# Attention phase: every sixth score unit multiplies its fp32 exponentials by an fp32 copy of the values instead of using the high/low half-precision split

A Trainium2 kernel in raw Bass, reviewed for correctness before it was run.

## The reference

~~~python
import numpy as np
import jax
import jax.numpy as jnp
def _softmax(x, axis=-1):
    return jax.nn.softmax(x, axis=axis)
def _gelu(x):
    return jax.nn.gelu(x, approximate=True)
def _silu(x):
    return jax.nn.silu(x)
def _sigmoid(x):
    return jax.nn.sigmoid(x)
def _layernorm(x, axis=-1, eps=1e-05):
    m = jnp.mean(x, axis=axis, keepdims=True)
    v = jnp.var(x, axis=axis, keepdims=True)
    return (x - m) / jnp.sqrt(v + eps)
def _scatter_add(tgt, idx, src, axis=0):
    return tgt.at[idx].add(src)
def _segment_sum(src, seg, n):
    return jax.ops.segment_sum(src, seg, n)
kernel_name = 'mk_adj_ffn_d2_adj_r2_7f5fae'
def setup_inputs(seed: int=0):
    np.random.seed(seed)
    _w = jnp.asarray
    def _rec_inputs():
        import jax
        import jax.numpy as jnp
        _gk = jax.random.key(seed)
        x = -0.0005207 + 1.001 * jax.random.normal(jax.random.fold_in(_gk, 1), (4096, 128), jnp.float32)
        _w = (1.0 + jnp.arange(4096, dtype=jnp.float32)) ** (-0.5)
        _w = _w / _w.mean()
        _pij = jnp.clip(0.00195312 * _w[:, None] * _w[None, :], 0.0, 1.0)
        _a = jax.random.uniform(jax.random.fold_in(_gk, 2), (4096, 4096)) < _pij
        _a = jnp.logical_or(_a, jnp.swapaxes(_a, -1, -2))
        _a = jnp.logical_or(_a, jnp.eye(4096, dtype=bool))
        _af = _a.astype(jnp.float32)
        _af = _af * jax.random.uniform(jax.random.fold_in(_gk, 3), (4096, 4096), jnp.float32, 0.05, 2.05)
        adj = _af
        return (x, adj)
    x, adj = _rec_inputs()
    def _L0_gnn_setup():
        import jax, jax.numpy as jnp
        import numpy as np
        N = 4096
        D = 128
        CUTOFF = 1.0
        MU = 1.0
        SIGMA = 0.5
        def sensitivity(r, mu, sigma):
            return jnp.exp(-(1.0 / r - 1.0 / mu) ** 2 / (2.0 * sigma * sigma))
        key = jax.random.key(seed)
        k_z, k_d, k_w = jax.random.split(key, 3)
        z = jax.random.normal(k_z, (N, D), dtype=jnp.float32)
        dist_matrix = jax.random.uniform(k_d, (N, N), dtype=jnp.float32) * 2.0 + 0.05
        W = jax.random.normal(k_w, (D, D), dtype=jnp.float32)
        B = jnp.zeros((D,), dtype=jnp.float32)
        return {'z': z, 'dist_matrix': dist_matrix, 'W': W, 'B': B}
    _L0_gnn_all = _L0_gnn_setup()
    _L0_gnn_in = {k: v for k, v in _L0_gnn_all.items() if k in ('W', 'B')}
    del _L0_gnn_all
    def _L0_ffn_setup():
        import jax, jax.numpy as jnp
        import numpy as np
        B, T, D, H, L = (16, 2048, 128, 128, 2)
        def _lstm(x, W_ih, W_hh, b_ih, b_hh):
            x_proj = jnp.einsum('btd,gd->btg', x, W_ih) + b_ih + b_hh
            h0 = jnp.zeros((x.shape[0], W_hh.shape[1]), x.dtype)
            c0 = jnp.zeros_like(h0)
            def step(carry, xp):
                h, c = carry
                gates = xp + h @ W_hh.T
                i, f, g, o = jnp.split(gates, 4, axis=-1)
                c = jax.nn.sigmoid(f) * c + jax.nn.sigmoid(i) * jnp.tanh(g)
                h = jax.nn.sigmoid(o) * jnp.tanh(c)
                return ((h, c), h)
            _, hs = jax.lax.scan(step, (h0, c0), jnp.swapaxes(x_proj, 0, 1))
            return jnp.swapaxes(hs, 0, 1)
        key = jax.random.key(seed)
        ks = jax.random.split(key, 9)
        s = 1.0 / np.sqrt(H)
        u = lambda k, shape: jax.random.uniform(k, shape, jnp.float32, -s, s)
        return {'x': jax.random.normal(ks[0], (B, T, D), jnp.float32), 'W_ih': u(ks[1], (4 * H, D)), 'W_hh': u(ks[2], (4 * H, H)), 'b_ih': u(ks[3], (4 * H,)), 'b_hh': u(ks[4], (4 * H,)), 'W_lin': u(ks[5], (L, H)), 'b_lin': u(ks[6], (L,)), 'fw_att': jnp.full((1, H), 0.001, jnp.float32), 'bw_att': jnp.full((1, H), 0.001, jnp.float32)}
    _L0_ffn_all = _L0_ffn_setup()
    _L0_ffn_in = {k: v for k, v in _L0_ffn_all.items() if k in ('W_ih', 'W_hh', 'b_ih', 'b_hh', 'W_lin', 'b_lin', 'fw_att', 'bw_att')}
    del _L0_ffn_all
    def _L1_gnn_setup():
        import jax, jax.numpy as jnp
        import numpy as np
        N, F, OUT = (4096, 128, 128)
        key = jax.random.key(seed)
        k1, k2, k3, k4 = jax.random.split(key, 4)
        features = jax.random.normal(k1, (N, F), dtype=jnp.float32)
        adj = jax.random.uniform(k2, (N, N), dtype=jnp.float32)
        gain = float(np.sqrt(2.0))
        b_n = gain * np.sqrt(6.0 / (F + F))
        neigh_W = jax.random.uniform(k3, (F, F), dtype=jnp.float32, minval=-b_n, maxval=b_n)
        b_l = gain * np.sqrt(6.0 / (2 * F + OUT))
        lin_W = jax.random.uniform(k4, (OUT, 2 * F), dtype=jnp.float32, minval=-b_l, maxval=b_l)
        return {'features': features, 'adj': adj, 'neigh_W': neigh_W, 'lin_W': lin_W}
    _L1_gnn_all = _L1_gnn_setup()
    _L1_gnn_in = {k: v for k, v in _L1_gnn_all.items() if k in ('neigh_W', 'lin_W')}
    del _L1_gnn_all
    def _L1_ffn_setup():
        import jax, jax.numpy as jnp
        import numpy as np
        B, T, C = (64, 192, 128)
        NH, NKV = (4, 2)
        HD = C // NH
        NREP = NH // NKV
        NE, TOPK = (8, 2)
        HID = int(8 / 3 * C)
        EPS_RMS = 1e-06
        def _rope_tables(t_len):
            inv_freq = 1.0 / 10000.0 ** (np.arange(0, HD, 2, dtype=np.float32) / HD)
            t = np.arange(t_len, dtype=np.float32)
            freqs = np.outer(t, inv_freq)
            emb = np.concatenate([freqs, freqs], axis=-1)
            return (jnp.asarray(np.cos(emb)), jnp.asarray(np.sin(emb)))
        def _rotate_half(x):
            h = x.shape[-1] // 2
            return jnp.concatenate([-x[..., h:], x[..., :h]], axis=-1)
        def _rmsnorm(v, w):
            return v * jax.lax.rsqrt(jnp.mean(v * v, axis=-1, keepdims=True) + EPS_RMS) * w
        key = jax.random.key(seed)
        ks = jax.random.split(key, 10)
        s = lambda k, shape: jax.random.normal(k, shape, jnp.float32) * 0.02
        return {'x': jax.random.normal(ks[0], (B, T, C), jnp.float32), 'ln1_w': jnp.ones((C,), jnp.float32), 'ln2_w': jnp.ones((C,), jnp.float32), 'wq': s(ks[1], (NH * HD, C)), 'wk': s(ks[2], (NKV * HD, C)), 'wv': s(ks[3], (NKV * HD, C)), 'wo': s(ks[4], (C, C)), 'router_w': s(ks[5], (NE, C)), 'w1': s(ks[6], (NE, HID, C)), 'w2': s(ks[7], (NE, C, HID)), 'w3': s(ks[8], (NE, HID, C))}
    _L1_ffn_all = _L1_ffn_setup()
    _L1_ffn_in = {k: v for k, v in _L1_ffn_all.items() if k in ('ln1_w', 'ln2_w', 'wq', 'wk', 'wv', 'wo', 'router_w', 'w1', 'w2', 'w3')}
    del _L1_ffn_all
    return {'x': x, 'adj': adj, 'L0_gnn_W': _L0_gnn_in['W'], 'L0_gnn_B': _L0_gnn_in['B'], 'L0_ffn_W_ih': _L0_ffn_in['W_ih'], 'L0_ffn_W_hh': _L0_ffn_in['W_hh'], 'L0_ffn_b_ih': _L0_ffn_in['b_ih'], 'L0_ffn_b_hh': _L0_ffn_in['b_hh'], 'L0_ffn_W_lin': _L0_ffn_in['W_lin'], 'L0_ffn_b_lin': _L0_ffn_in['b_lin'], 'L0_ffn_fw_att': _L0_ffn_in['fw_att'], 'L0_ffn_bw_att': _L0_ffn_in['bw_att'], 'L1_gnn_neigh_W': _L1_gnn_in['neigh_W'], 'L1_gnn_lin_W': _L1_gnn_in['lin_W'], 'L1_ffn_ln1_w': _L1_ffn_in['ln1_w'], 'L1_ffn_ln2_w': _L1_ffn_in['ln2_w'], 'L1_ffn_wq': _L1_ffn_in['wq'], 'L1_ffn_wk': _L1_ffn_in['wk'], 'L1_ffn_wv': _L1_ffn_in['wv'], 'L1_ffn_wo': _L1_ffn_in['wo'], 'L1_ffn_router_w': _L1_ffn_in['router_w'], 'L1_ffn_w1': _L1_ffn_in['w1'], 'L1_ffn_w2': _L1_ffn_in['w2'], 'L1_ffn_w3': _L1_ffn_in['w3']}
def reference(x, adj, L0_gnn_W, L0_gnn_B, L0_ffn_W_ih, L0_ffn_W_hh, L0_ffn_b_ih, L0_ffn_b_hh, L0_ffn_W_lin, L0_ffn_b_lin, L0_ffn_fw_att, L0_ffn_bw_att, L1_gnn_neigh_W, L1_gnn_lin_W, L1_ffn_ln1_w, L1_ffn_ln2_w, L1_ffn_wq, L1_ffn_wk, L1_ffn_wv, L1_ffn_wo, L1_ffn_router_w, L1_ffn_w1, L1_ffn_w2, L1_ffn_w3):
    import jax
    import jax.numpy as jnp
    def _L0_gnn_ref(z, dist_matrix, W, B):
        import jax, jax.numpy as jnp
        import numpy as np
        N = 4096
        D = 128
        CUTOFF = 1.0
        MU = 1.0
        SIGMA = 0.5
        def sensitivity(r, mu, sigma):
            return jnp.exp(-(1.0 / r - 1.0 / mu) ** 2 / (2.0 * sigma * sigma))
        msg = z @ W + B
        sens = sensitivity(dist_matrix, MU, SIGMA)
        weights = jnp.where(dist_matrix < CUTOFF, sens, 0.0)
        return weights @ msg
    def _L0_ffn_ref(x, W_ih, W_hh, b_ih, b_hh, W_lin, b_lin, fw_att, bw_att):
        import jax, jax.numpy as jnp
        import numpy as np
        B, T, D, H, L = (16, 2048, 128, 128, 2)
        def _lstm(x, W_ih, W_hh, b_ih, b_hh):
            x_proj = jnp.einsum('btd,gd->btg', x, W_ih) + b_ih + b_hh
            h0 = jnp.zeros((x.shape[0], W_hh.shape[1]), x.dtype)
            c0 = jnp.zeros_like(h0)
            def step(carry, xp):
                h, c = carry
                gates = xp + h @ W_hh.T
                i, f, g, o = jnp.split(gates, 4, axis=-1)
                c = jax.nn.sigmoid(f) * c + jax.nn.sigmoid(i) * jnp.tanh(g)
                h = jax.nn.sigmoid(o) * jnp.tanh(c)
                return ((h, c), h)
            _, hs = jax.lax.scan(step, (h0, c0), jnp.swapaxes(x_proj, 0, 1))
            return jnp.swapaxes(hs, 0, 1)
        lstm_out = _lstm(x, W_ih, W_hh, b_ih, b_hh)
        logits = jnp.einsum('bth,lh->btl', lstm_out, W_lin) + b_lin
        g = jax.lax.stop_gradient(jnp.argmax(logits, axis=-1).astype(lstm_out.dtype))[..., None]
        w = g * lstm_out
        inc = jnp.cumsum(w, axis=1)
        prefix = inc - w
        suffix = inc[:, -1:, :] - inc
        return 2.0 * lstm_out + prefix * fw_att + suffix * bw_att
    def _L1_gnn_ref(features, adj, neigh_W, lin_W):
        import jax, jax.numpy as jnp
        import numpy as np
        N, F, OUT = (4096, 128, 128)
        h = features @ neigh_W.T
        deg = adj.sum(axis=1, keepdims=True) + 1.0
        h = adj @ h / deg
        z = jnp.concatenate([features, h], axis=-1) @ lin_W.T
        return z
    def _L1_ffn_ref(x, ln1_w, ln2_w, wq, wk, wv, wo, router_w, w1, w2, w3):
        import jax, jax.numpy as jnp
        import numpy as np
        B, T, C = (64, 192, 128)
        NH, NKV = (4, 2)
        HD = C // NH
        NREP = NH // NKV
        NE, TOPK = (8, 2)
        HID = int(8 / 3 * C)
        EPS_RMS = 1e-06
        def _rope_tables(t_len):
            inv_freq = 1.0 / 10000.0 ** (np.arange(0, HD, 2, dtype=np.float32) / HD)
            t = np.arange(t_len, dtype=np.float32)
            freqs = np.outer(t, inv_freq)
            emb = np.concatenate([freqs, freqs], axis=-1)
            return (jnp.asarray(np.cos(emb)), jnp.asarray(np.sin(emb)))
        def _rotate_half(x):
            h = x.shape[-1] // 2
            return jnp.concatenate([-x[..., h:], x[..., :h]], axis=-1)
        def _rmsnorm(v, w):
            return v * jax.lax.rsqrt(jnp.mean(v * v, axis=-1, keepdims=True) + EPS_RMS) * w
        Bx, Tx, Cx = x.shape
        h = _rmsnorm(x, ln1_w)
        q = (h @ wq.T).reshape(Bx, Tx, NH, HD).transpose(0, 2, 1, 3)
        k = (h @ wk.T).reshape(Bx, Tx, NKV, HD).transpose(0, 2, 1, 3)
        v = (h @ wv.T).reshape(Bx, Tx, NKV, HD).transpose(0, 2, 1, 3)
        cos, sin = _rope_tables(Tx)
        cos, sin = (cos[None, None], sin[None, None])
        q = q * cos + _rotate_half(q) * sin
        k = k * cos + _rotate_half(k) * sin
        k = jnp.repeat(k, NREP, axis=1)
        v = jnp.repeat(v, NREP, axis=1)
        scores = jnp.einsum('bhtd,bhsd->bhts', q, k) / jnp.sqrt(jnp.float32(HD))
        causal = jnp.tril(jnp.ones((Tx, Tx), dtype=bool))
        scores = jnp.where(causal[None, None], scores, jnp.float32(-1e+30))
        att = jax.nn.softmax(scores, axis=-1)
        y = jnp.einsum('bhts,bhsd->bhtd', att, v).transpose(0, 2, 1, 3).reshape(Bx, Tx, Cx)
        x = x + y @ wo.T
        flat = _rmsnorm(x, ln2_w).reshape(-1, Cx)
        probs = jax.nn.softmax(flat @ router_w.T, axis=-1)
        tp, ti = jax.lax.top_k(probs, TOPK)
        tp = tp / (jnp.sum(tp, axis=-1, keepdims=True) + 1e-09)
        weights = jnp.sum(tp[..., None] * jax.nn.one_hot(ti, NE, dtype=flat.dtype), axis=1)
        out = jnp.zeros_like(flat)
        for e in range(NE):
            hh = jax.nn.silu(flat @ w1[e].T) * (flat @ w3[e].T)
            out = out + weights[:, e:e + 1] * (hh @ w2[e].T)
        return x + out.reshape(Bx, Tx, Cx)
    x = x + _L0_gnn_ref(_layernorm(x, axis=-1), adj, L0_gnn_W, L0_gnn_B)
    x = x + _L0_ffn_ref(_layernorm(x, axis=-1)[None], L0_ffn_W_ih, L0_ffn_W_hh, L0_ffn_b_ih, L0_ffn_b_hh, L0_ffn_W_lin, L0_ffn_b_lin, L0_ffn_fw_att, L0_ffn_bw_att)[0]
    x = x + _L1_gnn_ref(_layernorm(x, axis=-1), adj, L1_gnn_neigh_W, L1_gnn_lin_W)
    x = x + _L1_ffn_ref(_layernorm(x, axis=-1)[None], L1_ffn_ln1_w, L1_ffn_ln2_w, L1_ffn_wq, L1_ffn_wk, L1_ffn_wv, L1_ffn_wo, L1_ffn_router_w, L1_ffn_w1, L1_ffn_w2, L1_ffn_w3)[0]
    return x
_drawn_inputs = setup_inputs
def setup_inputs(seed=0):
    import zlib
    import numpy as np
    out = dict(_drawn_inputs(seed))
    spreads = {'L0_gnn_B': (0.0, 0.323),
     'L0_ffn_fw_att': (0.0010000000474974513, 0.6),
     'L0_ffn_bw_att': (0.0010000000474974513, 0.6),
     'L1_ffn_ln1_w': (1.0, 0.6),
     'L1_ffn_ln2_w': (1.0, 0.6)}
    factors = {'L0_ffn_W_ih': 3.372,
     'L0_ffn_W_hh': 8.0,
     'L0_ffn_b_ih': 8.0,
     'L0_ffn_b_hh': 8.0,
     'L0_ffn_W_lin': 8.0,
     'L0_ffn_b_lin': 8.0,
     'L1_ffn_wq': 8.0,
     'L1_ffn_wk': 8.0,
     'L1_ffn_wv': 8.0,
     'L1_ffn_wo': 8.0,
     'L1_ffn_router_w': 8.0,
     'L1_ffn_w1': 8.0,
     'L1_ffn_w2': 8.0,
     'L1_ffn_w3': 8.0}
    for name, (base, spread) in spreads.items():
        noise = np.random.default_rng([zlib.crc32(name.encode()), seed]).standard_normal(out[name].shape)
        drawn = base * np.exp(spread * noise) if base else spread * noise
        out[name] = jnp.asarray(drawn.astype(out[name].dtype))
    for name, factor in factors.items():
        out[name] = (out[name] * factor).astype(out[name].dtype)
    return out
~~~

## The kernel before

This version passed the check below.

Parts that the change does not touch are left out, as marked.

~~~python
import concourse.bass as bass
from concourse import mybir
from contextlib import ExitStack
import numpy as np
F32 = mybir.dt.float32
BF16 = mybir.dt.bfloat16
F16 = mybir.dt.float16
I32 = mybir.dt.int32
ACT = mybir.ActivationFunctionType
ALU = mybir.AluOpType
AX = mybir.AxisListType
RMAX = bass.bass_isa.ReduceOp.max
P = 128
N = 4096
NT = N // P
G = 512
NG = N // G
TPG = G // P
NHEAD, NKV, HD = 4, 2, 32
NE, HID = 8, 341
TINY = 1e-12
ROUTE_SCALE = 2.0 ** 12
VW = 3 * HD + 1
HCH = [(0, 128), (128, 128), (256, HID - 256)]
class Steps:
    def __init__(self, eng, sem, start=0):
        self.eng, self.sem, self.start, self.n = eng, sem, start, 0
    def mark(self, ins):
        self.n += 1
        ins.then_inc(self.sem, 1)
# ... lines 31 to 35 left out
class Phase:
# ... lines 37 to 44 left out
    def sb(self, name, shape, dt=F32):
        return self.stack.enter_context(self.nc.sbuf_tensor(f"{self.name}_{name}", shape, dt))
    def ps(self, name, shape, dt=F32):
        return self.stack.enter_context(self.nc.psum_tensor(f"{self.name}_{name}", shape, dt))
    def sem(self, name):
        s = self.nc.alloc_semaphore(f"{self.name}_{name}")
# ... lines 51 to 86 left out
def normalise(nc, name, T, src, dst, dst_t, rms_weight=None, eps=1e-5, tiles=NT):
    with Phase(nc, name) as ph:
# ... lines 89 to 99 left out
        def _(dve):
# ... lines 101 to 120 left out
            for t in range(tiles):
                if rms_weight is None:
                    nc.vector.tensor_scalar(dst[:, t, :], src[:, t, :], mv[:, t, 0:1], inv[:, t:t + 1],
                                            ALU.subtract, ALU.mult).then_inc(rows_ready, 1)
                else:
                    nc.vector.scalar_tensor_tensor(out=dst[:, t, :], in0=src[:, t, :], scalar=inv[:, t:t + 1],
# ... lines 127 to 153 left out
def project_rows(nc, name, src_t, weight, dst, bias=None):
    with Phase(nc, name) as ph:
# ... lines 156 to 159 left out
        def _(pe):
            for g in range(NG):
                if g >= 2:
                    pe.wait_ge(stored, g - 1)
                for k in range(TPG):
                    t = TPG * g + k
                    last = nc.tensor.matmul(pp[g % 2][:, k, :], src_t[:, t * P:(t + 1) * P], weight[:, :],
                                            start=True, stop=True)
                last.then_inc(multiplied, 1)
        @block.vector
        def _(dve):
            for g in range(NG):
                dve.wait_ge(multiplied, g + 1)
                o = dst[:, TPG * g:TPG * (g + 1), :]
                if bias is None:
# ... lines 175 to 179 left out
LEAD = 4
# ... lines 181 to 183 left out
def neighbour_product(nc, T):
    SB = 4
    NP = NT // SB
    NR = 4
    with Phase(nc, "gnn") as ph:
# ... lines 189 to 200 left out
        def _(sp):
            for u, (g, p) in enumerate(units):
                if u >= NR:
                    sp.wait_ge(multiplied, u - NR + 1)
                    sp.wait_ge(ring_added, u - NR + 1)
                src = T.D["adj"][g * TPG:(g + 1) * TPG, :, p * SB * P:(p + 1) * SB * P]
# ... lines 207 to 209 left out
        def _(pe):
# ... lines 211 to 218 left out
            for u, (g, p) in enumerate(units):
# ... lines 220 to 222 left out
                for s in range(SB):
                    last = nc.tensor.matmul(acc[g % 2][:, :], T.h[:, p * SB + s, :], ring[:, u % NR, :, s, :],
                                            start=(p == 0 and s == 0), stop=(p == NP - 1 and s == SB - 1))
                last.then_inc(multiplied, 1)
                if p == 2 and g >= 1:
                    count(g - 1)
            count(NG - 1)
        @block.scalar
        def _(act):
            for g in range(NG):
                act.wait_ge(multiplied, (g + 1) * NP)
                nc.scalar.copy(T.agg_t[:, g * G:(g + 1) * G], acc[g % 2][:, :]).then_inc(copied, 1)
        @block.vector
# ... lines 236 to 257 left out
QUAD = 4
PERIOD = 16
PIECE = 52
NPIECE = 10
LAG = 13 * PERIOD
GATES = [0, 1, 2, 3]
FIRST_GUESS = float(0x5F3759DF)
def lstm(nc, T):
    NQ = NT * NT // QUAD
    QPT = NT // QUAD
    NRING = 4
    NH = 4
    HALF = G // 2
    with Phase(nc, "lstm") as ph:
# ... lines 272 to 328 left out
        def _(pe):
# ... lines 330 to 335 left out
            def step(n):
                t, i = divmod(n, P)
                def part(w, g, k):
                    o = gate_o[t % 2][:, i:i + 1] if g == 3 else gates[t % 2][:, i, g:g + 1]
                    return nc.tensor.matmul(o, wrec[:, w, g, :], h_parts[:, (n - 1) % NH, k:k + 1], start=False,
                                            stop=True, skip_group_check=True)
                pe.wait_ge(high_ready, n + 1)
                for w in range(2):
                    for g in range(3):
                        part(w, g, 0)
                for w in range(2):
                    part(w, 3, 0)
                pe.wait_ge(low_ready, n + 1)
                part(0, 0, 1)
                part(0, 1, 1)
                part(0, 2, 1).then_inc(gates_ready, 1)
                part(0, 3, 1).then_inc(gate_o_ready, 1)
            def beside(v):
                q, r = quad_at(v, 2), v % PERIOD
                if q is not None and r < QUAD:
# ... lines 356 to 360 left out
                    nc.tensor.matmul(acc[t % 2][:, :], wt[:, q % 2, r, :], T.msg[:, (q % QPT) * QUAD + r, :],
                                     start=first, stop=True, skip_group_check=True).then_inc(multiplied, 1)
                t = tile_at(v, 11, 15)
                if t is not None:
# ... lines 365 to 434 left out
        def _(dve):
# ... lines 436 to 445 left out
            nc.vector.tensor_reduce(largest[:, 0:1], wtmp[:, :, :], AX.XY, ALU.max,
                                    apply_absolute_value=True).then_inc(largest_ready, 1)
            dve.wait_ge(largest_of_all, 1)
            s.done(nc.vector.tensor_scalar(scale[:, 0:1].bitcast(I32), largest[:, 1:2].bitcast(I32), 0x7F800000, None,
# ... lines 450 to 460 left out
            nc.vector.memset(tanhs[:, 3:4], 0.0).then_inc(c_kept, 1)
            nc.vector.memset(h_parts[:, NH - 1, 0:1], 0.0).then_inc(high_ready, 1)
            nc.vector.memset(h_parts[:, NH - 1, 1:2], 0.0).then_inc(low_ready, 1)
            def step(n):
                dve.wait_ge(tanhs_ready, n + 1)
# ... lines 466 to 470 left out
                nc.vector.scalar_tensor_tensor(out=h_parts[:, n % NH, 0:1], in0=tanh_o[:, :], scalar=1.0,
                                               in1=tanh_c, op0=ALU.add, op1=ALU.mult).then_inc(high_ready, 1)
                nc.vector.scalar_tensor_tensor(out=T.hid_t[:, n:n + 1], in0=tanh_o[:, :], scalar=1.0,
                                               in1=tanh_c, op0=ALU.add, op1=ALU.mult).then_inc(full_ready, 1)
                dve.wait_ge(full_ready, n + 1)
                dve.wait_ge(high_ready, n + 2)
                nc.vector.tensor_tensor(h_parts[:, n % NH, 1:2], T.hid_t[:, n:n + 1], h_parts[:, n % NH, 0:1],
                                        ALU.subtract).then_inc(low_ready, 1)
                dve.wait_ge(c_ready, n + 1)
                nc.vector.tensor_scalar(tanhs[:, 3:4], c_twice, 0.5, None, ALU.mult).then_inc(c_kept, 1)
            def beside(v):
                r = v % PERIOD
                q = quad_at(v, 0)
                if q is not None and r < NPIECE:
                    c = slice(r * PIECE, min((r + 1) * PIECE, G)) if r != NPIECE - 1 else slice(r * PIECE, G)
                    dve.wait_ge(dist_ready, 2 * q + 1 if c.stop <= HALF else 2 * q + 2)
                    if r == 0 and q >= 2:
                        dve.wait_ge(sq_ready, 2 * (q - 1))
                    nc.vector.reciprocal(rec[:, q % 2, c], dist[:, q % 3, c]).then_inc(rec_ready, 1)
                q = quad_at(v, 1)
                if q is not None and NPIECE <= r < NPIECE + QUAD:
# ... lines 492 to 494 left out
                    if q >= 2:
                        dve.wait_ge(multiplied, QUAD * (q - 2) + j + 1)
                    nc.vector.scalar_tensor_tensor(out=wt[:, q % 2, j, :], in0=dist[:, q % 3, c], scalar=1.0,
                                                   in1=sens[:, q % 2, c], op0=ALU.is_lt,
                                                   op1=ALU.mult).then_inc(wt_ready, 1)
                t = tile_at(v, 9, 14)
                if t is not None:
                    dve.wait_ge(multiplied, (t + 1) * NT)
                    nc.vector.tensor_tensor(T.x[:, t, :], T.x[:, t, :], acc[t % 2][:, :], ALU.add).then_inc(x_added, 1)
                t = tile_at(v, 9, 15)
# ... lines 505 to 644 left out
def combine_neighbours(nc, T):
    with Phase(nc, "combine") as ph:
# ... lines 647 to 655 left out
        def _(pe):
            pe.wait_ge(loaded, 16)
            for g in range(NG):
                if g >= 2:
                    pe.wait_ge(added, g - 1)
                for k in range(TPG):
                    c = slice((TPG * g + k) * P, (TPG * g + k + 1) * P)
                    nc.tensor.matmul(own[g % 2][:, k, :], T.xn_t[:, c], lin[:, 0, :], start=True, stop=True)
                    last = nc.tensor.matmul(nb[g % 2][:, k, :], T.agg_t[:, c], lin[:, 1, :], start=True, stop=True)
                last.then_inc(multiplied, 1)
        @block.vector
        def _(dve):
            for g in range(NG):
                dve.wait_ge(multiplied, g + 1)
                for k in range(TPG):
                    t = TPG * g + k
# ... lines 672 to 678 left out
def split_heads(nc, T):
    NQ, NK = NHEAD * HD, NKV * HD
    with Phase(nc, "heads") as ph:
# ... lines 682 to 709 left out
        PLACED = 16 * 3 * (NHEAD + NKV)
# ... lines 711 to 749 left out
        def _(pe):
            pe.wait_ge(wv_loaded, 16)
            pe.wait_ge(weights_ready, 2)
            for g in range(NG):
# ... lines 754 to 756 left out
                nc.tensor.matmul(q_plain[g % 2][:, :], wqk[:, 0:NQ], x, start=True, stop=True)
                nc.tensor.matmul(q_turned[g % 2][:, :], wqk[:, NQ:2 * NQ], x, start=True, stop=True).then_inc(q_projected, 1)
                if g >= 2:
                    pe.wait_ge(v_stored, g - 1)
# ... lines 761 to 766 left out
                nc.tensor.matmul(k_plain[:, :], wqk[:, 2 * NQ:2 * NQ + NK], x, start=True, stop=True)
                nc.tensor.matmul(k_turned[:, :], wqk[:, 2 * NQ + NK:], x, start=True, stop=True).then_inc(k_projected, 1)
        @block.vector
        def _(dve):
# ... lines 771 to 775 left out
            nc.vector.tensor_reduce(largest[:, 1:2], raw[:, 2 * NQ:2 * NQ + NK], AX.X, ALU.max,
                                    apply_absolute_value=True).then_inc(largest_ready, 1)
            dve.wait_ge(ln_loaded, 16)
            s.mark(nc.vector.tensor_reduce(largest_ln[:, :], ln[:, :], AX.X, ALU.max, apply_absolute_value=True))
# ... lines 780 to 814 left out
            def lows(g):
                b = g % 2
                dve.wait_ge(v_ready, g + 1)
                nc.vector.tensor_copy(T.v[:, TPG * g:TPG * (g + 1), :, :],
                                      vp[b][:, :, :].rearrange("p t (k d) -> p t k d", k=NKV)).then_inc(v_stored, 1)
                if g >= 2:
                    dve.wait_ge(placed[b], PLACED * (g // 2))
                dve.wait_ge(q_high_ready, g + 1)
                nc.vector.tensor_tensor(q_low[b][:, :], q[b][:, :], q_high[b][:, :], ALU.subtract).then_inc(q_low_ready, 1)
                dve.wait_ge(k_high_ready, g + 1)
                nc.vector.tensor_tensor(k_low[b][:, :], k[b][:, :], k_high[b][:, :], ALU.subtract).then_inc(k_low_ready, 1)
            for g in range(NG):
                turn(g)
# ... lines 828 to 831 left out
        def _(pool):
            pool.wait_ge(largest_ready, 1)
            nc.gpsimd.partition_all_reduce(largest_of_all[:, :], largest[:, :], P, RMAX).then_inc(all_ready, 1)
            nc.gpsimd.memset(T.v_parts[:, :, :, VW - 1:VW], 1.0).then_inc(ones_ready, 1)
            for g in range(NG):
                b = g % 2
# ... lines 838 to 851 left out
MAX_UNIT = 2.0 ** 15
def row_maxima(nc, T):
    K = 3 * HD
    with Phase(nc, "maxima") as ph:
# ... lines 856 to 868 left out
        def _(pe):
# ... lines 870 to 878 left out
            for u, (g, k, h, c) in enumerate(units):
# ... lines 880 to 884 left out
                for j in range(min(2, g + 1 - 2 * c)):
                    s = 2 * c + j
                    o = sc[u % 3][:, j, :]
                    last = nc.tensor.matmul(o, T.qs[h][0:K, t * P:(t + 1) * P], T.ks[h // 2][0:K, s * G:(s + 1) * G],
                                            start=True, stop=(s != g))
                    if s == g:
                        last = nc.tensor.matmul(o, T.ident16[:, :], T.future_keys[:, k, :], start=False, stop=True)
                last.then_inc(scored, 1)
            flatten(NG - 1)
        @block.vector
        def _(dve):
            for u, (g, k, h, c) in enumerate(units):
                w = min(2, g + 1 - 2 * c)
                t = g * TPG + k
                if h == 0 and c == 0 and t >= 2:
                    dve.wait_ge(neg_ready, t - 1)
                dve.wait_ge(scored, u + 1)
                nc.vector.reduce_max(part[:, k % 2, h, c:c + 1], sc[u % 3][:, 0:w, :].rearrange("p a s -> p (a s)"),
                                     AX.X).then_inc(reduced, 1)
                if h == NHEAD - 1 and c == g // 2:
                    dve.wait_ge(reduced, tiles_done[t])
                    if t >= 2:
                        dve.wait_ge(halves_ready, t - 1)
                    nc.vector.tensor_reduce(neg[:, k % 2, :], part[:, k % 2, :, 0:g // 2 + 1], AX.X, ALU.max,
                                            negate=True).then_inc(neg_ready, 1)
                    dve.wait_ge(neg_ready, t + 1)
                    if g >= 2:
                        dve.wait_ge(flat_ready, g - 1)
                    nc.vector.tensor_scalar(halves[g % 2][:, k, :, 0], neg[:, k % 2, :], 1 / MAX_UNIT, None,
                                            ALU.mult).then_inc(high_ready, 1)
                    dve.wait_ge(high_ready, t + 1)
                    nc.vector.scalar_tensor_tensor(out=halves[g % 2][:, k, :, 1], in0=neg[:, k % 2, :],
                                                   scalar=1 / MAX_UNIT, in1=halves[g % 2][:, k, :, 0],
                                                   op0=ALU.mult, op1=ALU.subtract).then_inc(halves_ready, 1)
        @block.gpsimd
        def _(pool):
            def part(i):
                return T.v_parts[:, :, :, i * HD:(i + 1) * HD]
            s = Steps(pool, split)
            s.done(nc.gpsimd.tensor_copy(part(0), T.v[:, :, :, :]))
            s.done(nc.gpsimd.tensor_tensor(T.v[:, :, :, :], T.v[:, :, :, :], part(0), ALU.subtract))
            s.done(nc.gpsimd.tensor_copy(part(1), T.v[:, :, :, :]))
            s.done(nc.gpsimd.tensor_tensor(part(2), T.v[:, :, :, :], part(1), ALU.subtract))
        @block.scalar
        def _(act):
            for g in range(NG):
                act.wait_ge(flat_ready, g + 1)
                for h in range(NHEAD):
                    last = nc.scalar.copy(T.qs[h][3 * HD:3 * HD + 2, g * G:(g + 1) * G], flat[:, h, :])
                last.then_inc(placed, 1)
def attend(nc, T):
    PROB_SHIFT = 8.0
    K = 3 * HD + 2
    NB = 4
    BEHIND = 4
    with Phase(nc, "attend") as ph:
        sc = [ph.ps(f"sc{i}", [P, 2, G]) for i in range(2)]
        heads = [ph.ps(f"heads{h}", [VW, G]) for h in range(NHEAD)]
        exp32 = [T.xn_t[:, i * 2 * G:(i + 1) * 2 * G].rearrange("p (k q) -> p k q", k=2) for i in range(NB)]
        high = [ph.sb(f"high{i}", [P, 2, G], F16) for i in range(NB)]
        low = [ph.sb(f"low{i}", [P, 2, G], F16) for i in range(NB)]
        ot = ph.sb("ot", [VW, NHEAD, G])
        wo = ph.sb("wo", [VW, NHEAD, P + 1])
        inv = ph.sb("inv", [P, 2, NHEAD])
        loaded, wo_zeroed, wo_one = ph.sem("loaded"), ph.sem("wo_zeroed"), ph.sem("wo_one")
        scored, exps_ready, multiplied = ph.sem("scored"), ph.sem("exps_ready"), ph.sem("multiplied")
        high_ready, low_ready = ph.sem("high_ready"), ph.sem("low_ready")
        heads_out, projected = ph.sem("heads_out"), ph.sem("projected")
        inv_ready, head_added, added = ph.sem("inv_ready"), ph.sem("head_added"), ph.sem("added")
        block = ph.block()
        units = [(g, 2 * pair, h) for g in range(NG) for pair in range(2 * (g + 1)) for h in range(NHEAD)]
        first_of = [units.index((g, 0, 0)) for g in range(NG)] + [len(units)]
        def queries(u):
            g, tile, h = units[u]
            return slice(2 * P if tile == TPG * g + 2 else 0, G)
        def after(u, n):
            for g in range(NG - 1):
                if u == first_of[g + 1] + n:
                    return g
            return None
        @block.sync
        def _(sp):
            sp.wait_ge(wo_zeroed, 1)
            for part in range(3):
                sp.dma_start(wo[part * HD:(part + 1) * HD, :, 0:P],
                             T.D["wo"].rearrange("(h d) o -> d h o", d=HD)).then_inc(loaded, 16)
        @block.tensor
        def _(pe):
            def score(u):
                g, tile, h = units[u]
                c = queries(u)
                if u >= 2:
                    pe.wait_ge(exps_ready, u - 1)
                for k in range(2):
                    o = sc[u % 2][:, k, c]
                    last = nc.tensor.matmul(o, T.ks[h // 2][0:K, (tile + k) * P:(tile + k + 1) * P],
                                            T.qs[h][0:K, g * G + c.start:(g + 1) * G],
                                            start=True, stop=(tile < TPG * g))
                    if tile >= TPG * g:
                        last = nc.tensor.matmul(o, T.ident16[:, :], T.past_queries[:, tile - TPG * g + k, c],
                                                start=False, stop=True)
                last.then_inc(scored, 1)
            def multiply(u):
                g, tile, h = units[u]
                c = queries(u)
                if u == first_of[g] and g >= 1:
                    pe.wait_ge(heads_out, NHEAD * g)
                pe.wait_ge(low_ready, u + 1)
                for k in range(2):
                    values = T.v_parts[:, tile + k, h // 2, :]
                    for part in (high, low):
                        last = nc.tensor.matmul(heads[h][:, c], values, part[u % NB][:, k, c],
                                                start=(tile == 0 and k == 0 and part is high),
                                                stop=True, skip_group_check=True)
                last.then_inc(multiplied, 1)
            def project(g, k):
                if g * TPG + k >= 2:
                    pe.wait_ge(added, g * TPG + k - 1)
                for h in range(NHEAD):
                    o = sc[k % 2][:, h // 2, (h % 2) * (P + 1):(h % 2 + 1) * (P + 1)]
                    last = nc.tensor.matmul(o, ot[:, h, k * P:(k + 1) * P], wo[:, h, :], start=True, stop=True)
                last.then_inc(projected, 1)
            pe.wait_ge(loaded, 3 * 16)
            pe.wait_ge(wo_one, 1)
            for u in range(len(units)):
                for k in range(TPG):
                    g = after(u, BEHIND + 2 + k // 2 * 2)
                    if g is not None:
                        if k % 2 == 0:
                            pe.wait_ge(heads_out, NHEAD * (g + 1))
                            pe.wait_ge(exps_ready, u)
                        project(g, k)
                for k in range(TPG):
                    g = after(u, BEHIND + 2 + k)
                    if g is not None:
                        pe.wait_ge(added, TPG * g + k + 1)
                score(u)
                if u >= BEHIND:
                    multiply(u - BEHIND)
            for u in range(len(units) - BEHIND, len(units)):
                multiply(u)
            pe.wait_ge(heads_out, NHEAD * NG)
            for k in range(TPG):
                project(NG - 1, k)
        @block.scalar
        def _(act):
            unit = act.alloc_register("score_unit")
            act.reg_load(unit, T.score_unit[0:1, 0:1].bitcast(I32))
            def heads_away(g):
                act.wait_ge(multiplied, first_of[g + 1])
                if g >= 1:
                    act.wait_ge(projected, TPG * g)
                for h in range(NHEAD):
                    nc.scalar.copy(ot[:, h, :], heads[h][:, :]).then_inc(heads_out, 1)
            for u in range(len(units)):
                c = queries(u)
                act.wait_ge(scored, u + 1)
                if u >= NB:
                    act.wait_ge(low_ready, u - NB + 1)
                exp = nc.scalar.activation(exp32[u % NB][:, :, c], sc[u % 2][:, :, c], ACT.Exp, bias=PROB_SHIFT,
                                           scale=unit)
                if u % 2:
                    if u >= NB:
                        act.wait_ge(multiplied, u - NB + 1)
                    exp = nc.scalar.activation(high[u % NB][:, :, c], sc[u % 2][:, :, c], ACT.Exp, bias=PROB_SHIFT,
                                               scale=unit)
                exp.then_inc(exps_ready, 1)
                g = after(u, BEHIND - 1)
                if g is not None:
                    heads_away(g)
            heads_away(NG - 1)
        @block.gpsimd
        def _(pool):
            nc.gpsimd.memset(wo[:, :, :], 0.0).then_inc(wo_zeroed, 1)
            pool.wait_ge(wo_zeroed, 1)
            nc.gpsimd.memset(wo[VW - 1:VW, :, P:P + 1], 1.0).then_inc(wo_one, 1)
        @block.vector
        def _(dve):
            def add_tile(g, k):
                t = TPG * g + k
                dve.wait_ge(projected, t + 1)
                s2 = sc[k % 2][:, :, 0:2 * (P + 1)].rearrange("p a (b c) -> p a b c", b=2)
                if t >= 2:
                    dve.wait_ge(added, t - 1)
                nc.vector.reciprocal(inv[:, k % 2, :].rearrange("p (a b) -> p a b", a=2),
                                     s2[:, :, :, P]).then_inc(inv_ready, 1)
                dve.wait_ge(inv_ready, t + 1)
                for h in range(NHEAD):
                    ins = nc.vector.scalar_tensor_tensor(out=T.xn[:, t, :], in0=s2[:, h // 2, h % 2, 0:P],
                                                         scalar=inv[:, k % 2, h:h + 1], in1=T.xn[:, t, :],
                                                         op0=ALU.mult, op1=ALU.add)
                    if h < NHEAD - 1:
                        ins.then_inc(head_added, 1)
                        dve.wait_ge(head_added, (NHEAD - 1) * t + h + 1)
                ins.then_inc(added, 1)
            for u in range(len(units)):
                c = queries(u)
                dve.wait_ge(exps_ready, u + 1)
                if u >= NB:
                    dve.wait_ge(multiplied, u - NB + 1)
                if u % 2 == 0:
                    nc.vector.tensor_copy(high[u % NB][:, :, c], exp32[u % NB][:, :, c]).then_inc(high_ready, 1)
                    dve.wait_ge(high_ready, u // 2 + 1)
                nc.vector.tensor_tensor(low[u % NB][:, :, c], exp32[u % NB][:, :, c], high[u % NB][:, :, c],
                                        ALU.subtract).then_inc(low_ready, 1)
                for n in range(2):
                    g = after(u, 2 + 2 * n)
                    if g is not None:
                        add_tile(g, 2 * n)
                        add_tile(g, 2 * n + 1)
            for k in range(TPG):
                add_tile(NG - 1, k)
def route(nc, T):
    with Phase(nc, "route") as ph:
        rw = ph.sb("rw", [P, NE])
        e = ph.sb("e", [P, NT, NE])
        neg = ph.sb("neg", [P, NT])
        logits = ph.sb("logits", [P, NT, NE])
        top = ph.sb("top", [P, NT, 8])
        idx = ph.sb("idx", [P, NT, 8], mybir.dt.uint32)
        best = ph.sb("best", [P, 2, NT])
        number = ph.sb("number", [P, NE])
        s1 = ph.sb("s1", [P, NT])
        hot = ph.sb("hot", [P, 2, NT, NE])
        high16 = ph.sb("high16", [P, NT, NE], F16)
        parts = ph.sb("parts", [P, NT, 2, NE])
        lp = ph.ps("lp", [P, NT, NE])
        back = [ph.ps(f"back{i}", [2 * NE, G]) for i in range(2)]
        loaded, multiplied, less_max_ready, exps_ready = (ph.sem(n) for n in ("loaded", "multiplied", "less_max_ready", "exps_ready"))
        route_zeroed, w1_loaded, w3_loaded, w2_loaded = (ph.sem(n) for n in ("route_zeroed", "w1_loaded", "w3_loaded", "w2_loaded"))
        weights_ready, transposed, copied, chain = (ph.sem(n) for n in ("weights_ready", "transposed", "copied", "chain"))
# ... lines 1116 to 1126 left out
        def _(pe):
            pe.wait_ge(loaded, 16)
            for t in range(NT):
                last = nc.tensor.matmul(lp[:, t, :], T.xn_t[:, t * P:(t + 1) * P], rw[:, :], start=True, stop=True)
            last.then_inc(multiplied, 1)
            pe.wait_ge(weights_ready, 1)
            for g in range(NG):
# ... lines 1134 to 1141 left out
        def _(act):
            act.wait_ge(less_max_ready, 1)
            nc.scalar.activation(e[:, :, :], logits[:, :, :], ACT.Exp).then_inc(exps_ready, 1)
            for g in range(NG):
                act.wait_ge(transposed, g + 1)
# ... lines 1147 to 1149 left out
        def _(dve):
# ... lines 1151 to 1157 left out
            for j, (w, w_loaded) in enumerate(((T.w1, w1_loaded), (T.w3, w3_loaded))):
                dve.wait_ge(w_loaded, 16)
                s.mark(nc.vector.tensor_reduce(T.largest[:, 1 + j:2 + j], w[:, :, :], AX.XY, ALU.max,
                                               apply_absolute_value=True))
            dve.wait_ge(multiplied, 1)
            s.done(nc.vector.tensor_copy(logits[:, :, :], lp[:, :, :]))
            s.done(nc.vector.tensor_reduce(neg[:, :], logits[:, :, :], AX.X, ALU.max, negate=True))
            nc.vector.tensor_tensor(logits[:, :, :], logits[:, :, :], wide(neg[:, :]), ALU.add).then_inc(less_max_ready, 1)
            dve.wait_ge(exps_ready, 1)
            s.done(nc.vector.tensor_reduce(s1[:, :], e[:, :, :], AX.X, ALU.add))
            s.done(nc.vector.reciprocal(s1[:, :], s1[:, :]))
# ... lines 1169 to 1193 left out
            nc.vector.scalar_tensor_tensor(out=parts[:, :, 1, :], in0=hot[:, 0, :, :], scalar=ROUTE_SCALE,
                                           in1=high16[:, :, :], op0=ALU.mult, op1=ALU.subtract).then_inc(weights_ready, 1)
def experts(nc, T, out):
    NC = len(HCH)
    FIRST_AND_OTHERS = (slice(0, 1), slice(1, NE))
    with Phase(nc, "experts") as ph:
# ... lines 1200 to 1230 left out
        def _(pe):
# ... lines 1232 to 1234 left out
            def ups(g, b, e):
                pe.wait_ge(weight_ready, LEAD + g * NE + e)
                nc.tensor.matmul(spread[:, :], sel[:, e, :], T.route_t[:, bass.ds(g * G, G)],
                                 start=True, stop=True).then_inc(spread_ready, 1)
                if e == 0:
                    pe.wait_ge(f_low, LEAD + g + 1)
# ... lines 1241 to 1304 left out
        def _(dve):
# ... lines 1306 to 1318 left out
            def low_of_f(g, b):
                dve.wait_ge(f_high, LEAD + g + 1)
                nc.vector.scalar_tensor_tensor(out=f[b][:, 1, :], in0=T.xn_t[:, bass.ds(g * G, G)], scalar=scale[:, 0:1],
                                               in1=f[b][:, 0, :], op0=ALU.mult, op1=ALU.subtract).then_inc(f_low, 1)
            def add_group(g):
                o = T.x[:, bass.ds(g * TPG, TPG), :].rearrange("p t c -> p (t c)")
# ... lines 1325 to 1330 left out
            for n, which in enumerate(FIRST_AND_OTHERS):
                for j, w in enumerate((T.w1, T.w3)):
                    dve.wait_ge(w_high, 2 * n + j + 1)
                    nc.vector.scalar_tensor_tensor(out=w13[:, j, 1, which, :], in0=w[:, which, :], scalar=scale[:, 1:2],
                                                   in1=w13[:, j, 0, which, :], op0=ALU.mult,
                                                   op1=ALU.subtract).then_inc(w_low, 1)
            with dve.Fori(0, NG // 2) as gg:
                for b in range(2):
# ... lines 1339 to 1406 left out
def program(nc, D, out):
    T = Tensors()
    Phase.used.clear()
    with ExitStack() as ctx:
        def sb(name, shape, dt=F32):
            return ctx.enter_context(nc.sbuf_tensor(name, shape, dt))
# ... lines 1413 to 1419 left out
        with ExitStack() as first:
            ctx_first = first.enter_context
            T.gnn_w = ctx_first(nc.sbuf_tensor("gnn_w", [P, P], F32))
            T.gnn_b = ctx_first(nc.sbuf_tensor("gnn_b", [P, P], F32))
            T.wih = ctx_first(nc.sbuf_tensor("wih", [P, 4 * P], F32))
            T.whh = ctx_first(nc.sbuf_tensor("whh", [P, 4 * P], F32))
            T.bias_rows = ctx_first(nc.sbuf_tensor("bias_rows", [P, 2, 4 * P], F32))
            T.msg = ctx_first(nc.sbuf_tensor("msg", [P, NT, P], F32))
# ... lines 1428 to 1430 left out
            T.hid_t = ctx_first(nc.sbuf_tensor("hid_t", [P, N], F32))
            lstm(nc, T)
            add_sequence_sums(nc, T)
        with ExitStack() as second:
            def sb2(name, shape, dt=F32):
                return second.enter_context(nc.sbuf_tensor(name, shape, dt))
            T.h = sb2("h", [P, NT, P])
            T.agg_t = sb2("agg_t", [P, N])
            T.deg = sb2("deg", [P, NT])
            T.neigh_w = sb2("neigh_w", [P, P])
            load(nc, "neigh", (T.neigh_w[:, :], D["neigh_w"]))
            normalise(nc, "norm2", T, T.x, T.xn, T.xn_t)
            project_rows(nc, "neigh", T.xn_t, T.neigh_w, T.h)
            neighbour_product(nc, T)
            combine_neighbours(nc, T)
        clear_semaphores(nc)
        normalise(nc, "norm3", T, T.x, T.xn, None)
        with ExitStack() as third:
            def sb3(name, shape, dt=F32):
                return third.enter_context(nc.sbuf_tensor(name, shape, dt))
            with ExitStack() as fourth:
                T.h1 = fourth.enter_context(nc.sbuf_tensor("h1", [P, NT, P], F32))
                T.ln_w = fourth.enter_context(nc.sbuf_tensor("ln_w", [P, P], F32))
                load(nc, "ln1", (T.ln_w[:, :], D["ln1"].broadcast_to([P, P])))
                normalise(nc, "rms1", T, T.xn, T.h1, T.xn_t, rms_weight=T.ln_w, eps=1e-6)
            T.qs = [sb3(f"qs{h}", [P, N], F16) for h in range(NHEAD)]
            T.ks = [sb3(f"ks{h}", [P, N], F16) for h in range(NKV)]
            T.score_unit = sb3("score_unit", [P, 1])
            T.v_parts = sb3("v_parts", [P, NT, NKV, VW], BF16)
            T.ident16 = sb3("ident16", [P, P], F16)
            T.past_queries = sb3("past_queries", [P, TPG, G], BF16)
            with ExitStack() as till_attend:
                T.v = till_attend.enter_context(nc.sbuf_tensor("v", [P, NT, NKV, HD], F32))
                split_heads(nc, T)
                T.future_keys = till_attend.enter_context(nc.sbuf_tensor("future_keys", [P, TPG, G], BF16))
                make_masks(nc, T)
                row_maxima(nc, T)
            attend(nc, T)
        with ExitStack() as fifth:
            T.route_t = fifth.enter_context(nc.sbuf_tensor("route_t", [P, N], F16))
            T.w1, T.w3 = (fifth.enter_context(nc.sbuf_tensor(n, [P, NE, HID], F32)) for n in ("w1", "w3"))
            T.w2 = fifth.enter_context(nc.sbuf_tensor("w2", [P, NE, len(HCH), P], F32))
            T.largest = fifth.enter_context(nc.sbuf_tensor("largest", [P, 3], F32))
            with ExitStack() as sixth:
                T.h2 = sixth.enter_context(nc.sbuf_tensor("h2", [P, NT, P], F32))
                T.ln_w = sixth.enter_context(nc.sbuf_tensor("ln_w2", [P, P], F32))
                load(nc, "ln2", (T.ln_w[:, :], D["ln2"].broadcast_to([P, P])))
                normalise(nc, "rms2", T, T.xn, T.h2, T.xn_t, rms_weight=T.ln_w, eps=1e-6)
            route(nc, T)
            experts(nc, T, out)
def rope_tables():
    inv = 1.0 / 10000.0 ** (np.arange(0, HD, 2, dtype=np.float32) / HD)
    freqs = np.outer(np.arange(N, dtype=np.float32), inv)
    emb = np.concatenate([freqs, freqs], axis=-1)
    cos, sin = np.cos(emb).T, np.sin(emb).T
    sign = np.where(np.arange(HD) < HD // 2, -1.0, 1.0).astype(np.float32)[:, None]
    return np.tile(cos, (P // HD, 1)), np.tile(sin * sign, (P // HD, 1))
def adjacency_blocks(adj):
    return np.ascontiguousarray(adj.reshape(NT, P, NT, P).transpose(0, 3, 2, 1)).reshape(NT, P, NT * P)
def layouts(inputs):
    a = {k: np.asarray(v) for k, v in inputs.items()}
    t = lambda w: np.ascontiguousarray(np.swapaxes(w, -1, -2))
    row = lambda w: np.ascontiguousarray(w.reshape(1, -1))
    cos, sin = rope_tables()
    heads = np.concatenate([a["L1_ffn_wq"], a["L1_ffn_wk"]]).reshape(NHEAD + NKV, HD, P)
    swapped = np.concatenate([heads[:, HD // 2:], heads[:, :HD // 2]], axis=1)
    wqk = np.concatenate([heads[:NHEAD], swapped[:NHEAD], heads[NHEAD:], swapped[NHEAD:]])
# ... lines 1498 to 1509 left out
def kernel(**inputs):
# ... lines 1511 to 1514 left out
    D = {k: nc.dram_tensor(f"in_{k}", v.shape, mybir.dt.from_np(v.dtype), kind="ExternalInput").ap()
         for k, v in arrays.items()}
    out = nc.dram_tensor("out", [N, P], F32, kind="ExternalOutput").ap()
# ... lines 1518 to 1521 left out
~~~

## The change

The attention loop splits each unit's fp32 exponentials into two fp16 parts and multiplies both by a three-part bf16 copy of the values, which loads the Vector and Scalar engines. The change makes every sixth unit "whole": its fp32 exponentials go straight into an fp32 matmul against a new tensor `T.v_whole`, so the split is skipped for that unit. `T.v_whole` keeps the column layout of `v_parts` (values, zeros, a column of ones), so both kinds of unit accumulate into the same PSUM heads. The waits on `low_ready` are recounted with `halved`, and reuse of a whole unit's `exp32` slot waits on `multiplied`.

~~~diff
--- before.py
+++ after.py
@@ -920,8 +920,11 @@
         def _(pool):
             def part(i):
                 return T.v_parts[:, :, :, i * HD:(i + 1) * HD]
             s = Steps(pool, split)
+            s.mark(nc.gpsimd.tensor_copy(T.v_whole[:, :, :, 0:HD], T.v[:, :, :, :]))
+            s.mark(nc.gpsimd.memset(T.v_whole[:, :, :, HD:VW - 1], 0.0))
+            s.mark(nc.gpsimd.memset(T.v_whole[:, :, :, VW - 1:VW], 1.0))
             s.done(nc.gpsimd.tensor_copy(part(0), T.v[:, :, :, :]))
             s.done(nc.gpsimd.tensor_tensor(T.v[:, :, :, :], T.v[:, :, :, :], part(0), ALU.subtract))
             s.done(nc.gpsimd.tensor_copy(part(1), T.v[:, :, :, :]))
             s.done(nc.gpsimd.tensor_tensor(part(2), T.v[:, :, :, :], part(1), ALU.subtract))
@@ -936,8 +939,9 @@
     PROB_SHIFT = 8.0
     K = 3 * HD + 2
     NB = 4
     BEHIND = 4
+    WHOLE = 6
     with Phase(nc, "attend") as ph:
         sc = [ph.ps(f"sc{i}", [P, 2, G]) for i in range(2)]
         heads = [ph.ps(f"heads{h}", [VW, G]) for h in range(NHEAD)]
         exp32 = [T.xn_t[:, i * 2 * G:(i + 1) * 2 * G].rearrange("p (k q) -> p k q", k=2) for i in range(NB)]
@@ -956,8 +960,12 @@
         first_of = [units.index((g, 0, 0)) for g in range(NG)] + [len(units)]
         def queries(u):
             g, tile, h = units[u]
             return slice(2 * P if tile == TPG * g + 2 else 0, G)
+        def whole(u):
+            return u % WHOLE == WHOLE - 1
+        def halved(u):
+            return u - u // WHOLE
         def after(u, n):
             for g in range(NG - 1):
                 if u == first_of[g + 1] + n:
                     return g
@@ -988,9 +996,16 @@
                 g, tile, h = units[u]
                 c = queries(u)
                 if u == first_of[g] and g >= 1:
                     pe.wait_ge(heads_out, NHEAD * g)
-                pe.wait_ge(low_ready, u + 1)
+                if whole(u):
+                    pe.wait_ge(exps_ready, u + 1)
+                    for k in range(2):
+                        last = nc.tensor.matmul(heads[h][:, c], T.v_whole[:, tile + k, h // 2, :], exp32[u % NB][:, k, c],
+                                                start=False, stop=True, skip_group_check=True)
+                    last.then_inc(multiplied, 1)
+                    return
+                pe.wait_ge(low_ready, halved(u + 1))
                 for k in range(2):
                     values = T.v_parts[:, tile + k, h // 2, :]
                     for part in (high, low):
                         last = nc.tensor.matmul(heads[h][:, c], values, part[u % NB][:, k, c],
@@ -1039,12 +1054,15 @@
             for u in range(len(units)):
                 c = queries(u)
                 act.wait_ge(scored, u + 1)
                 if u >= NB:
-                    act.wait_ge(low_ready, u - NB + 1)
+                    if whole(u - NB):
+                        act.wait_ge(multiplied, u - NB + 1)
+                    else:
+                        act.wait_ge(low_ready, halved(u - NB + 1))
                 exp = nc.scalar.activation(exp32[u % NB][:, :, c], sc[u % 2][:, :, c], ACT.Exp, bias=PROB_SHIFT,
                                            scale=unit)
-                if u % 2:
+                if u % 2 and not whole(u):
                     if u >= NB:
                         act.wait_ge(multiplied, u - NB + 1)
                     exp = nc.scalar.activation(high[u % NB][:, :, c], sc[u % 2][:, :, c], ACT.Exp, bias=PROB_SHIFT,
                                                scale=unit)
@@ -1078,16 +1096,17 @@
                         dve.wait_ge(head_added, (NHEAD - 1) * t + h + 1)
                 ins.then_inc(added, 1)
             for u in range(len(units)):
                 c = queries(u)
-                dve.wait_ge(exps_ready, u + 1)
-                if u >= NB:
-                    dve.wait_ge(multiplied, u - NB + 1)
-                if u % 2 == 0:
-                    nc.vector.tensor_copy(high[u % NB][:, :, c], exp32[u % NB][:, :, c]).then_inc(high_ready, 1)
-                    dve.wait_ge(high_ready, u // 2 + 1)
-                nc.vector.tensor_tensor(low[u % NB][:, :, c], exp32[u % NB][:, :, c], high[u % NB][:, :, c],
-                                        ALU.subtract).then_inc(low_ready, 1)
+                if not whole(u):
+                    dve.wait_ge(exps_ready, u + 1)
+                    if u >= NB:
+                        dve.wait_ge(multiplied, u - NB + 1)
+                    if u % 2 == 0:
+                        nc.vector.tensor_copy(high[u % NB][:, :, c], exp32[u % NB][:, :, c]).then_inc(high_ready, 1)
+                        dve.wait_ge(high_ready, u // 2 + 1)
+                    nc.vector.tensor_tensor(low[u % NB][:, :, c], exp32[u % NB][:, :, c], high[u % NB][:, :, c],
+                                            ALU.subtract).then_inc(low_ready, 1)
                 for n in range(2):
                     g = after(u, 2 + 2 * n)
                     if g is not None:
                         add_tile(g, 2 * n)
@@ -1456,8 +1475,9 @@
             T.qs = [sb3(f"qs{h}", [P, N], F16) for h in range(NHEAD)]
             T.ks = [sb3(f"ks{h}", [P, N], F16) for h in range(NKV)]
             T.score_unit = sb3("score_unit", [P, 1])
             T.v_parts = sb3("v_parts", [P, NT, NKV, VW], BF16)
+            T.v_whole = sb3("v_whole", [P, NT, NKV, VW])
             T.ident16 = sb3("ident16", [P, P], F16)
             T.past_queries = sb3("past_queries", [P, TPG, G], BF16)
             with ExitStack() as till_attend:
                 T.v = till_attend.enter_context(nc.sbuf_tensor("v", [P, NT, NKV, HD], F32))
~~~

## The check

The check is the build for the chip, then a run in the instruction-level simulator with its race detector on. The run must end, and the outputs must be finite and agree with the reference within bounds. The ways it can end:

A. it passes
B. a data race: two accesses to the same memory (SBUF, PSUM or DRAM) that nothing orders, a PSUM bank conflict among them
C. a semaphore race: a wait that different increments can meet, or an increment or clear that is not ordered with a wait and can change what the wait sees
D. deadlock or hang: instructions wait on each other for ever, whether the build finds the cycle, the simulator stops, or the run times out
E. NaN or inf turns up in an output or on the way
F. wrong values: finite, but they differ from the reference by more than the check allows
G. a read of memory that was never written or still holds another tile's data, or an access out of bounds
H. the build refuses the kernel: no space, an operand or instruction that the hardware rules do not allow, or a check of the builder such as low-precision accumulation
I. the chip stops the program with an error

## The review, before the run

**PSUM accumulation in `heads[h]` (least trusted).** Each head has one bank, reused by all eight groups. In the old path the bank restarts through `start=(tile == 0 and k == 0 and part is high)`. The whole path always passes `start=False`. That is correct only if no whole unit is the first unit of its group and head.

- Group g has 8(g+1) units, so `first_of` is 0, 8, 24, 48, 80, 120, 168, 224, and 288 at the end.
- The units with tile 0 are `first_of[g] + h` for h = 0..3. A unit is whole when u % 6 == 5.
- `first_of` mod 6 is 0, 2, 0, 0, 2, 0, 0, 2. Where it is 2, h = 3 lands on residue 5.
- Units 11 = (1, 0, 3), 83 = (4, 0, 3) and 227 = (7, 0, 3) are therefore whole and open their groups.

No matmul restarts `heads[3]` in groups 1, 4 and 7, since later units there have tile > 0. The PSUM page of the Trainium skill says a matmul without the first flag adds wherever the written bit is set, and that engine reads leave the bits alone. The previous group set every bit of this bank. Group 1's head 3 thus becomes group 0's numerators and denominators plus its own, column by column; group 4 inherits from 3, and group 7 from 6. `skip_group_check=True` removes the group check.

The effect is finite. The ones column is summed in the same way, so the reciprocal is still of a positive number. Both denominators hold exponentials shifted by the row maximum, so the stale part has comparable weight. Head 3 is wrong in 3 × 512 = 1536 of 4096 rows. The error goes through `wo` (scaled by 8) into the second norm, the top-2 routing and the experts, so it should be far beyond rounding.

**`exp32` slots.** ACT overwrites slot u % 4 after `multiplied >= u - NB + 1` if the old unit was whole, otherwise after `low_ready >= halved(u - NB + 1)`. PE reads a whole slot after `exps_ready >= u + 1`. Writer and reader are ordered.

**`low_ready` counts.** `halved(x) = x - x // 6` is the number of split units among the first x. Vector increments once per split unit, so PE and ACT wait for the right value.

**`high_ready`.** Whole units are 5, 11, 17 and so on, all odd. The even-unit count `u // 2 + 1` is unchanged.

**`high` and `low` slots.** Writers still wait on `multiplied >= u - NB + 1`, and PE increments it once per unit of either kind.

**Deadlock.** ACT at unit w+4 waits for multiply(w). PE issues that right after score(w+4), which needs only `exps_ready >= w + 3`. Around `project` and `add_tile`, the units first+2 and first+4 are never whole, and low(first+2) precedes the wait on `projected`. No cycle.

**Heads evacuation.** `pe.wait_ge(heads_out, NHEAD * g)` still precedes the group's first multiply. The stale accumulation is ordered and is not a race.

**`T.v_whole` contents.** Columns 0:32, 32:96 and 96 are all written. The copy from `T.v` and both memsets come before the first `s.done`, whose wait on the running count should cover all four increments before `T.v` is changed in place. The phase boundary orders this with `attend`.

**Shapes and dtypes.** Both matmul operands are fp32; the output is 97 × 512 fp32 at most, one bank. The narrowed column slice `c` is used on both write and read, so no unwritten columns are read.

**Space.** `v_whole` adds 24,832 bytes per partition. The tensors live in `attend` come to about 166 KiB. The locals of `split_heads` are partly hidden, which leaves a small risk.

Chances: A 4, B 2, C 1, D 1, E 1, F 87, G 1, H 3, I 0.

Forecast: F

## The result

The version gave wrong values.

~~~text
output 0 (4096, 128): relative error 2.127e-01 (under 2e-2 is asked for); farthest at (797, 23): 71.09932708740234 for -7.1707305908203125
~~~

## The repair

A later version passed the same check. Against the failing version:

~~~diff
--- before.py
+++ after.py
@@ -995,19 +995,19 @@
             def multiply(u):
                 g, tile, h = units[u]
                 c = queries(u)
                 if u == first_of[g] and g >= 1:
                     pe.wait_ge(heads_out, NHEAD * g)
                 if whole(u):
                     pe.wait_ge(exps_ready, u + 1)
                     for k in range(2):
                         last = nc.tensor.matmul(heads[h][:, c], T.v_whole[:, tile + k, h // 2, :], exp32[u % NB][:, k, c],
-                                                start=False, stop=True, skip_group_check=True)
+                                                        start=(tile == 0 and k == 0), stop=True, skip_group_check=True)
                     last.then_inc(multiplied, 1)
                     return
                 pe.wait_ge(low_ready, halved(u + 1))
                 for k in range(2):
                     values = T.v_parts[:, tile + k, h // 2, :]
                     for part in (high, low):
                         last = nc.tensor.matmul(heads[h][:, c], values, part[u % NB][:, k, c],
                                                 start=(tile == 0 and k == 0 and part is high),
                                                 stop=True, skip_group_check=True)
~~~

## Why

**The fault.** The new branch of `multiply(u)` issues its matmuls with `start=False, stop=True, skip_group_check=True`. The branch it bypasses restarts the bank by `start=(tile == 0 and k == 0 and part is high)`. That restart is what separates one group of queries from the next, because `heads[h]` is a single bank per head used by all eight groups. A whole unit that opens a group for its head drops the restart.

**Which units those are.** Group g has 2(g + 1) pairs times 4 heads, so 8(g + 1) units, and `first_of` runs 0, 8, 24, 48, 80, 120, 168, 224, 288. The only units with tile 0 are `first_of[g] + h`. With `WHOLE = 6` a unit is whole when u % 6 is 5. The values of `first_of` for the eight groups leave remainder 0 or 2, so residue 5 occurs only for h = 3 where the remainder is 2. That gives unit 11 (group 1), unit 83 (group 4) and unit 227 (group 7).

**Order of events.** Take unit 11.

- ACT copies the group 0 result out in `heads_away(0)`, and PE has already waited for it by `pe.wait_ge(heads_out, NHEAD * g)` at unit 8.
- PE then runs unit 11 with `start=False` on `heads[3]`. The bank still holds group 0's sums, and the written bits of its columns are set from group 0's matmuls. The PSUM page of the Trainium skill says such a matmul adds.
- No later unit of group 1 for head 3 has tile 0, so nothing restarts the bank before `heads_away(1)`.

Row q of group 1 therefore gets head 3 as (old numerator + new numerator) / (old denominator + new denominator), the old part coming from the query in the same column of group 0. Group 4 mixes with group 3 and group 7 with group 6. It does not compound further, since units 51 and 171, which open groups 3 and 6 for head 3, are split units and restart the bank.

**The message.** The worst element is at row 797. That is group 1 (rows 512 to 1023), column 285, so its head 3 is mixed with that of row 285. The values stay finite because the ones column is summed along with the rest. The total of 0.2127 against 2e-2 fits 1536 of 4096 rows having one head wrong, then passing through `wo`, the norm, routing and experts.

**The repair.** It replaces `start=False` with `start=(tile == 0 and k == 0)` in the whole branch. For units 11, 83 and 227 the k = 0 matmul now clears the bits and overwrites all 512 columns: tile 0 never equals `TPG * g + 2`, so `queries(u)` gives the full slice. The k = 1 matmul then accumulates. Whole units with tile > 0 behave as before. This is a cure, since it restores the missing restart rather than relaxing a check. The altered indentation of that argument line does nothing. No wait, count or layout was touched, and the passing run shows that none needed to be for this check.

**Not settled.** The message gives one location and one overall error. It does not list the wrong rows or show how much of the gap at row 797 comes from attention itself and how much from changed routing. No run of the attention phase alone is shown.

## On a chip

Yes, a chip would also give wrong numbers, with no error raised. The PSUM page of the Trainium skill states that on trn2 a matmul without the first flag adds wherever the written bit is set, that only TensorE instructions change the bits, and that the chip does not guard these rules. This program was not run on a chip.

## The review in hindsight

The forecast was right in both letter and cause. The deciding step was to set `start=False` against the `start=(tile == 0 and k == 0 and part is high)` it stood in for, and then to test whether a whole unit can ever open a group. The remainders of `first_of` modulo 6 gave units 11, 83 and 227, hence head 3 in groups 1, 4 and 7. The reported row 797 lies in group 1, and the repair changes exactly that argument.

The review also closed the ways to another letter by counting: `halved` against the `low_ready` increments, the parity of whole units for `high_ready`, and the `multiplied` wait for slots of `exp32`. The repaired version leaves all of these as they were and passes. The small risk it kept for space did not come true.

## What to carry to other kernels

When a second path is added into a PSUM accumulation, list every unit that can be the first into the bank after it was evacuated, and check that each path restarts the bank there. A selection by a modulus can hit the unit that opens a group for one of its banks only sometimes, so work out the remainders for all groups and not only the first: here group 0 was clean and group 1 was not. Evacuating a bank in the right order does not reset it. With `skip_group_check=True` in the code, the start flags need to be counted by hand.
